# A change to a kernel

A Trainium2 kernel in raw Bass. Each change is traced through the code before it is run; then its result is given, and at the end why.

## The inputs

From the reference program:

~~~python
kernel_name = 'mk_gps_d1_gnn_r8_2c2545'
~~~

The reference program's inputs, by name, type and shape:

~~~text
x: float32 [6250, 256]
src: int32 [106250]
dst: int32 [106250]
L0_gnn_W0_0: float32 [256, 512]
L0_gnn_b0_0: float32 [512]
L0_gnn_W1_0: float32 [256, 512]
L0_gnn_b1_0: float32 [512]
L0_gnn_W0_1: float32 [512, 256]
L0_gnn_b0_1: float32 [256]
L0_gnn_W1_1: float32 [512, 256]
L0_gnn_b1_1: float32 [256]
L0_mix_Wq: float32 [256, 256]
L0_mix_bq: float32 [256]
L0_mix_Wk: float32 [256, 256]
L0_mix_bk: float32 [256]
L0_mix_Wv: float32 [256, 256]
L0_mix_bv: float32 [256]
L0_mix_Wfc: float32 [256, 256]
L0_mix_bfc: float32 [256]
L0_ffn_Wg: float32 [256, 8]
L0_ffn_bg: float32 [8]
L0_ffn_bias: float32 [8]
L0_ffn_W1: float32 [8, 256, 512]
L0_ffn_b1: float32 [8, 512]
L0_ffn_W2: float32 [8, 512, 256]
L0_ffn_b2: float32 [8, 256]
~~~

## The kernel

This version passes the check below. Parts that the changes do not touch are left out, as marked.

~~~python
import concourse.bass as bass
from concourse import mybir
from contextlib import ExitStack
F32, F16, I32 = mybir.dt.float32, mybir.dt.float16, mybir.dt.int32
U32, BF16 = mybir.dt.uint32, mybir.dt.bfloat16
ALU, ACT, AX = mybir.AluOpType, mybir.ActivationFunctionType, mybir.AxisListType
RADD = bass.bass_isa.ReduceOp.add
P = 128
N, D, F, EXPERTS, HEADS = 6250, 256, 512, 8, 8
EDGES = 106250
T = -(-N // P)
LAST = N - (T - 1) * P
# ... lines 13 to 20 left out
RB = 10
DA, DB, DJ = 8, 16, 13
ABLK = T + 1
STORE = ((0, 5), (5, 9), (9, 13))
TC = T + 3
QB = 4
Q = TC // QB
LEAD = 3
S = 2048.0
W = 7
HALF = ((0, 4), (4, 3))
OVROW = T * P
BLK = 256
NBLK = (2 * N + EXPERTS * (BLK - 1)) // BLK
REG = -(-(N + BLK) // BLK) * BLK
# ... lines 36 to 41 stand in the diff
def gps_layer(nc, io):
    ctx = ExitStack()
    with ctx:
        ctx.enter_context(nc.allow_non_contiguous_dma(reason="bias columns"))
        def sb(name, shape, dt=F32):
            return ctx.enter_context(nc.sbuf_tensor(name, shape, dt))
        def sem(name):
            return ctx.enter_context(nc.semaphore(name))
        feat_dram = nc.dram_tensor("feat_dram", [(T + 1) * P, 2 * D], F16).ap()
        sum_dram = nc.dram_tensor("sum_dram", [(T + 2) * P, 2 * D], F32).ap()
        a_dram = nc.dram_tensor("a_dram", [T, P, ABLK * P], F16).ap()
        ends_dram = nc.dram_tensor("ends_dram", [2, P, E], I32).ap()
        w_dram = nc.dram_tensor("w_dram", [EXPERTS, P, 8 * F], F16).ap()
        rows_dram = nc.dram_tensor("rows_dram", [ROWS, ROWW // 2], F32).ap()
        xT_dram = nc.dram_tensor("xT_dram", [T * P, D], F32).ap()
        RW = sb("RW", [P, 2 * 8 * F + T * 2 * D], F16)
# ... lines 58 to 60 left out
        R3h = R3[:, :].bitcast(F16)
        class Words:
            def __init__(self):
                self.at = 0
            def i32(self, n):
                self.at += n
                assert self.at <= T * D, self.at
                return R3i[:, self.at - n:self.at]
            def f32(self, n):
                self.at += n
                assert self.at <= T * D, self.at
                return R3[:, self.at - n:self.at]
            def f16(self, n):
                n = -(-n // 2)
                self.at += n
                assert self.at <= T * D, self.at
                return R3h[:, 2 * (self.at - n):2 * self.at]
# ... lines 78 to 83 left out
        key1 = wr.f16(T * CAP)
        key2, ends = (wr.f16(T * CAP * 2).rearrange("p (c k) -> p c k", k=2) for _ in range(2))
# ... lines 86 to 88 left out
        same = wr.f16(PACK * CAP * CAP)
        ahead = wr.f16(PACK * CAP * CAP)
        wr.at = at_pairs
        below = wr.f16(T * NS)
        sampI = wr.i32(NS)
        sampF = wr.f16(NS)
        cntS = wr.f16(U)
        cntF = wr.f32(T)
        wr.at = at_pairs
        cover = wr.f16(T * TC)
        wr.at = 0
        digitI = wr.i32((T + 1) * TC)
        TT = sb("TT", [P, (T + 1) * TC], F16)
        TU = sb("TU", [P, (T + 1) * TC], F16)
        iotaR = sb("iotaR", [P, P], F16)
        iotaU = sb("iotaU", [P, U], F16)
        tiles = sb("tiles", [P, T])
        back = sb("back", [P, T])
        half = sb("half", [P, 1])
        earlier = sb("earlier", [P, CAP * CAP], F16)
        flip = sb("flip", [P, P], F16)
# ... lines 110 to 114 left out
        digitA = sb("digitA", [P, DA], F16)
        digitB = sb("digitB", [P, DB], F16)
        samej = sb("samej", [P, DJ * DB], F16)
        stepA = sb("stepA", [P, DA], F16)
        sameb = sb("sameb", [P, DB], F16)
# ... lines 120 to 122 left out
        stepT = sb("stepT", [P, DA], F16)
        iotaB = sb("iotaB", [P, P], F16)
        keys = [sb(f"keys{i}", [P, TC, 2], F16) for i in range(2)]
        ident16 = sb("ident16", [P, P], F16)
        ident = sb("ident", [P, P])
        zeros16 = sb("zeros16", [P, P], F16)
        neg4 = sb("neg4", [P, 4, P], F16)
        ones = sb("ones", [P, P])
# ... lines 131 to 135 left out
        bhs = sb("bhs", [P, 4])
        zb = sb("zb", [P, D])
        Ms = sb("Ms", [P, 2, D])
        degF = sb("degF", [P, T])
        rd1 = sb("rd1", [P, T])
        rd2 = sb("rd2", [P, T])
        sums = sb("sums", [P, 4])
        iota8 = sb("iota8", [P, 8])
        zeros32 = sb("zeros32", [P, ROWW // 2])
        toks = sb("toks", [P, T])
        turns = sb("turns", [P, NBLK])
        cred = sb("cred", [P, 2])
        iscA = sb("iscA", [P, EXPERTS])
        csA = sb("csA", [P, EXPERTS])
        b1A = sb("b1A", [P, EXPERTS * 4])
# ... lines 151 to 156 stand in the diff
        smalli = small[:, :].bitcast(I32)
        vals = small[:, 16:19]
        hsc, csc = small[:, 48:49], small[:, 49:50]
        unsc, ysc = small[:, 54:55], small[:, 55:56]
        sbh = small[:, 60:64]
        BIG = 17330
        big = sb("big", [P, BIG])
        bigh = big[:, :].bitcast(F16)
        bigi = big[:, :].bitcast(I32)
        def BB(q):
            return q % 4 if q < 12 else 4
        def blocks(q):
            return QB if q < Q - 1 else 2
        def Y4(i):
            return 4 + (i % 3 if i < 6 else 3)
        banks = [ctx.enter_context(nc.psum_tensor(f"bank{i}", [P, 512], F32)) for i in range(8)]
        bank0h = banks[0][:, :].bitcast(F16)
        class Space:
            def __init__(self, at=0):
                self.at = at
            def f32(self, *shape):
# ... lines 178 to 182 left out
                assert self.at <= BIG, self.at
                return ap
            def f16(self, *shape):
                n = 1
                for s in shape:
                    n *= s
                ap = bigh[:, 2 * self.at:2 * self.at + n]
                self.at += -(-n // 2)
                assert self.at <= BIG, self.at
                return ap
            def i32(self, *shape):
# ... lines 194 to 198 left out
                assert self.at <= BIG, self.at
                return ap
        sp1 = Space()
        OH = [sp1.f16(CAP * U) for _ in range(2)]
        at_L = sp1.at
        V = [sp1.f16(CAP * 2 * U) for _ in range(3)]
        R1 = [sp1.f16(CAP * P) for _ in range(2)]
        at_T = at_L + 4 * 2 * D
        sqs = big[:, at_T:at_T + 1024]
        base = [sp1.f16(U) for _ in range(2)]
        prod = sp1.f16(CAP * U)
        held = sp1.f32(CAP)
        rank2 = sp1.f16(CAP * 2).rearrange("p (c k) -> p c k", k=2)
        A12 = sp1.f16(2 * T * U).rearrange("p (k n) -> p k n", k=2)
# ... lines 213 to 221 left out
        assert sp2.at <= at_T
# ... lines 223 to 229 left out
        OT = [sp3b.f16(P * QB).rearrange("p (b m) -> p b m", b=QB) for _ in range(Q)]
        OU = [sp3b.f16(P * QB).rearrange("p (b m) -> p b m", b=QB) for _ in range(Q)]
        at_ab = 2 * sp3b.at
        Ab = [sp3b.f16(QB * P) for _ in range(Q)]
# ... lines 234 to 241 left out
        xrow = [sp3b.f16(ROWW) for _ in range(2)]
        xtg = sp3b.f16(2 * D)
        pick = [sp3b.f32(2 * 8).rearrange("p (k n) -> p k n", k=2) for _ in range(2)]
        oneh = [sp3b.f16(8) for _ in range(2)]
        seen = sp3b.f16(8)
# ... lines 247 to 256 left out
        gpart = sp3b.f16(2 * 24).bitcast(BF16).rearrange("p (k g n) -> p k g n", k=2, g=3)
        spo = Space(sp3b.at)
        oX = spo.f16(2 * D)
        oA = spo.f32(2 * D)
        oN = spo.f32(2 * D)
        oSel = spo.f16(P)
# ... lines 263 to 269 left out
        oHt, oHl = spd.f16(U), spd.f16(P)
        degT = spd.f32(P)
        spa = Space(spo.at)
        TTb = spa.f16((T + 1) * TC)
        oneA, oneB = spa.f16(TC * DA), spa.f16(TC * DB)
        keyb = spa.f16(TC * 2).rearrange("p (c k) -> p c k", k=2)
        assert spa.at <= spo.at + EXPERTS * D
        spz = Space(first_row)
        Z, Y = spz.f16(14 * DB), spz.f16(P)
        assert spz.at <= first_row + 2 * D
        sp4 = Space()
        hhi4, hlo4 = (sp4.f16(4 * W * P).rearrange("p (f n) -> p f n", f=4) for _ in range(2))
        h4 = [sp4.f32(4 * P) for _ in range(4)]
        WcP = [sp4.f16(4 * 2 * D).rearrange("p (f n) -> p f n", f=4) for _ in range(2)]
        xT4 = [sp4.f32(W * D) for _ in range(2)]
        ylo = sp4.f32(D)
        wraw = sp4.f32(4 * F)
        wsq = sp4.f32(2 * F)
        wout = sp4.f16(8 * F)
        braw = sp4.f32(4)
        sq3, nr3, nv3 = sp4.f32(3), sp4.f32(3), sp4.f32(3)
        ex3, cl3 = sp4.i32(3), sp4.f32(3)
# ... lines 292 to 301 stand in the diff
        yg = [sp5.f32(2 * D).rearrange("p (j n) -> p j n", j=2) for _ in range(2)]
        gates = sp5.f32(NBLK * 2 * GATE)
        wt = [sp5.f32(2) for _ in range(2)]
        to = [sp5.i32(2) for _ in range(2)]
        sp6 = Space()
        nbf, endf, dltf = (sp6.f32(8) for _ in range(3))
        cnti, nbi = sp6.i32(8), sp6.i32(8)
        tri8 = sp6.f32(8 * 8).rearrange("p (a b) -> p a b", a=8)
        past = sp6.f32(NBLK * 8).rearrange("p (b e) -> p b e", e=8)
        jump = sp6.f32(NBLK * 8).rearrange("p (b e) -> p b e", e=8)
        expf, rowf, row2, need, alike = (sp6.f32(NBLK) for _ in range(5))
        assert sp5.at <= first_row and sp6.at <= first_row, (sp5.at, sp6.at, first_row)
        TOP = BIG - (4 * NBLK + 8 + 8 + 8 * 8 + NBLK + 8 * 5 + 24 + 8 + 2 * P // 2 + 16)
        spt = Space(TOP)
        rowI, expI, padI, needI, clearI = spt.i32(NBLK), spt.i32(NBLK), spt.i32(8), spt.i32(NBLK), spt.i32(NBLK)
# ... lines 317 to 322 left out
        iotab = spt.f32(NBLK)
        base8 = spt.f32(8)
        lower, ones16 = spt.f16(P), spt.f16(P)
        assert spt.at <= BIG
        for s in (sp3b, spo, sp5, sp6):
            assert s.at <= TOP, (s.at, TOP)
        for s in (sp1, sp4):
            assert s.at <= lasting, (s.at, lasting)
        assert spo.at + EXPERTS * D <= TOP, (spo.at, TOP)
        bankh = [b[:, :].bitcast(F16) for b in banks]
        def w1(e, part, k, f):
            return RW[:, bass.ds(e * (8 * F) + (part * 2 * F + k * F + f * P), P)]
# ... lines 335 to 404 left out
        s_hr = sem("s_hr")
        s_hl = sem("s_hl")
        s_yp = sem("s_yp")
        s_yh = sem("s_yh")
        s_zc = sem("s_zc")
        s_yl = sem("s_yl")
# ... lines 411 to 425 left out
        s_l2 = sem("s_l2")
        s_lp = sem("s_lp")
        s_lr = sem("s_lr")
        s_we = sem("s_we")
        s_wg = sem("s_wg")
        s_gv = sem("s_gv")
        s_gp = sem("s_gp")
        s_lv = sem("s_lv")
        s_le = sem("s_le")
        s_g2 = sem("s_g2")
        s_oneh = sem("s_oneh")
        s_prefix = sem("s_prefix")
        s_slot2 = sem("s_slot2")
        s_cr = sem("s_cr")
        s_sx = [sem(f"s_sx{i}") for i in range(2)]
# ... lines 441 to 449 stand in the diff
        s_dp = sem("s_dp")
        s_da = sem("s_da")
        s_yg = sem("s_yg")
        s_sum = [sem(f"s_sum{i}") for i in range(2)]
        s_x2 = sem("s_x2")
        block = ctx.enter_context(nc.Block())
        @block.sync
        def _(sp):
            sp.wait_ge(s_start, 1)
            zrows = zeros32[:, :].rearrange("p (a c) -> p a c", a=1).to_broadcast([P, 2, ROWW // 2])
            v = io["dst"][0:(P - 1) * E].rearrange("(p c) -> p c", c=E)
            sp.dma_start(eD[0:112, 0:E], v[0:112, :]).then_inc(s_edges, 16)
            sp.dma_start(eD[112:127, 0:E], v[112:127, :]).then_inc(s_edges, 16)
            sp.dma_start(eD[127:128, 0:LASTE],
                         io["dst"][(P - 1) * E:EDGES].rearrange("(a n) -> a n", a=1)).then_inc(s_edges, 16)
            sp.dma_start(xin[0], io["x"][0:P, :]).then_inc(s_x[0], 16)
            sp.dma_start(xin[1], io["x"][P:2 * P, :]).then_inc(s_x[1], 16)
            def stretch(t):
# ... lines 468 to 470 left out
                r = sp.value_load(winI[0:1, t:t + 1], min_val=0, max_val=EDGES - WIN)
# ... lines 472 to 506 left out
            sp.dma_start(rows_dram[SPARE_ROW:ROWS, :].rearrange("(p j) c -> p j c", j=2), zrows).then_inc(s_pad, 16)
            with sp.Fori(0, T) as t:
# ... lines 509 to 513 left out
            def load4(g, par):
                rows4 = xT_dram[g * (W * P):(g + 1) * (W * P), :] if isinstance(g, int) else \
                    xT_dram[bass.ds(g * (W * P), W * P), :]
                sp.dma_start(xT4[par].rearrange("p (t c) -> p t c", t=W),
# ... lines 518 to 523 left out
            with sp.Fori(1, T // W // 2) as k:
                for par in range(2):
                    sp.wait_ge(s_yp, k * (2 * W) + par * W)
                    load4(2 * k + par, par)
            sp.wait_ge(s_yp, T - W)
            load4(T // W - 1, 0)
            sp.wait_ge(s_yp, W + T)
            sp.wait_ge(s_wst, 16 * EXPERTS)
            sp.wait_ge(s_yl, 1 + T)
# ... lines 533 to 535 left out
            def load_a(t, par, free=None):
                if free is not None:
                    sp.wait_ge(s_ap[1], free)
                for h, (n0, n1) in enumerate(((0, 6 * QB * P), (6 * QB * P, ABLK * P))):
                    rows_a = a_dram[t, :, n0:n1] if isinstance(t, int) else \
# ... lines 541 to 555 left out
            with sp.Fori(0, T // 2 - 1) as k:
                for i in range(2):
                    t = 2 * k + i + 1
                    load_a(t + 1, i, t)
                    rows_x(t)
            load_a(T - 1, 0, T - 2)
            rows_x(T - 2)
            sp.wait_ge(s_xrf, T)
            sp.dma_start(xres[0:LAST, :], io["x"][(T - 1) * P:N, :]).then_inc(s_xr, 16)
            sp.dma_start(io["out"][(T - 2) * P:(T - 1) * P, :], R3[:, (T - 2) * D:(T - 1) * D]).then_inc(s_x2, 16)
            sp.wait_ge(s_xrf, T + 1)
            sp.dma_start(io["out"][(T - 1) * P:N, :], R3[0:LAST, (T - 1) * D:T * D]).then_inc(s_x2, 16)
            sp.wait_ge(s_tab, 1)
            for e in range(EXPERTS):
                r = sp.value_load(padI[0:1, e:e + 1], min_val=0, max_val=SPARE_ROW - BLK)
                sp.dma_start(rows_dram[bass.ds(r, BLK), :].rearrange("(p j) c -> p j c", j=2), zrows)\
                  .then_inc(s_pad, 16)
# ... lines 573 to 591 stand in the diff
            allow = dict(allow_small_or_imprecise_dtypes=True)
            nc.gpsimd.iota(zrow[:, :], [[0, 1]], base=OVROW, channel_multiplier=1, **allow)
            nc.gpsimd.iota(iotaR[:, :], [[1, P]], base=0, channel_multiplier=0, **allow)
            nc.gpsimd.iota(iotaU[:, :], [[1, U]], base=0, channel_multiplier=0, **allow)
            nc.gpsimd.iota(turns[:, :], [[32, NBLK // 2], [32, 2]], base=0, channel_multiplier=0, **allow)
            nc.gpsimd.iota(toks[:, :], [[-P, T]], base=N, channel_multiplier=-1, **allow)
            nc.gpsimd.iota(tiles[:, :], [[1, T]], base=0, channel_multiplier=0, **allow)
            nc.gpsimd.iota(back[:, :], [[-1, T]], base=T, channel_multiplier=0, **allow)
            nc.gpsimd.iota(digitA[:, :], [[DB, DA]], base=0, channel_multiplier=0, **allow)
            nc.gpsimd.iota(digitB[:, :], [[1, DB]], base=0, channel_multiplier=0, **allow)
            nc.gpsimd.iota(lane[:, :], [[0, 1]], base=0, channel_multiplier=1)
            nc.gpsimd.memset(samej[:, :], 1.0)
            nc.gpsimd.memset(ones16, 1.0)
            nc.gpsimd.memset(earlier[:, :], 1.0)
            nc.gpsimd.memset(flip[:, :], 0.0)
# ... lines 607 to 627 left out
            nc.gpsimd.memset(ident16[:, :], 0.0)
            nc.gpsimd.memset(ones[:, :], 1.0)
# ... lines 630 to 633 left out
            nc.gpsimd.iota(iotab, [[1, NBLK]], base=0, channel_multiplier=0, **allow)
# ... lines 635 to 638 left out
            for m in (ident, ident16):
# ... lines 640 to 653 left out
            def wait(s, n):
                pool.drain()
                pool.wait_ge(s, n)
                nc.gpsimd.tensor_tensor(pwait[:, 0:1], ones[:, 0:1], ones[:, 0:1], ALU.add)
            def overflow(L):
                if L == 0:
# ... lines 660 to 666 left out
                    wait(s_ends, 96)
                pool.dma_start(feat_dram[0:T * P, :].rearrange("(t p) c -> p t c", p=P),
                               R2[:, :].rearrange("p (t c) -> p t c", t=T)).then_inc(s_of[L], 16)
                pool.dma_start(feat_dram[T * P:(T + 1) * P, :], zeros32[:, 0:D].bitcast(F16)).then_inc(s_of[L], 16)
# ... lines 671 to 674 left out
                wait(s_of[L], 64)
                with pool.Fori(0, E) as c:
                    for i in range(2):
# ... lines 678 to 680 left out
                        wait(s_oi[L], m * 16 + 16)
                        wait(s_oj[L], m * 16 + 16)
# ... lines 683 to 686 left out
                        wait(s_o5v[L], m + 1)
                        pool.indirect_dma_start(out=sum_dram, out_offset=bass.IndirectOffsetOnAxis(ap=ow, axis=0),
                                                in_=oN, in_offset=None).then_inc(s_os[L], 16)
                        wait(s_os[L], m * 16 + 16)
                with pool.Fori(0, T) as t:
                    pool.dma_start(oA, sum_dram[bass.ds(t * P, P), :]).then_inc(s_ol[L], 16)
                    wait(s_o6[L], t + 1)
            lacking = pool.value_load(flag[0:1, 0:1])
# ... lines 695 to 700 left out
            def expert(e, first):
                if not first:
                    wait(s_wst, e * 16)
# ... lines 704 to 712 left out
                wait(s_wq, e + 1)
                nc.gpsimd.partition_all_reduce(nr3, sq3, P, RADD).then_inc(s_wr, 1)
                wait(s_wh, e + 1)
                wait(s_wo, e + 1)
# ... lines 717 to 719 left out
            with pool.Fori(1, EXPERTS) as e:
                expert(e, False)
            pool.wait_ge(s_yl, 1 + T)
# ... lines 723 to 728 left out
                pool.dma_start(RW[:, e * 8 * F:(e + 1) * 8 * F], w_dram[e, :, :]).then_inc(s_we, 16)
            pool.wait_ge(s_yp, W + T)
            for e in range(2):
                weights(e)
            def scatter(t, par, rows=P):
                wait(s_slot2, t + 1)
                for k in range(2):
                    pool.indirect_dma_start(
                        out=rows_dram, out_offset=bass.IndirectOffsetOnAxis(ap=slot2[par][0:rows, k:k + 1], axis=0),
                        in_=xrow[par].bitcast(F32)[0:rows, :], in_offset=None).then_inc(s_sx[par], 16)
            with pool.Fori(0, T // 2) as k:
                scatter(2 * k, 0)
                scatter(2 * k + 1, 1)
            scatter(T - 1, 0, LAST)
            pool.wait_ge(s_ap[1], T)
# ... lines 744 to 767 stand in the diff
        def _(dve):
            v = nc.vector
            v.memset(eD[:, LASTE:E], OVROW).then_inc(s_start, 1)
            v.memset(small[:, 2:3], 0.0).then_inc(s_xtc, 1)
            v.memset(small[:, 13:14], 0.0).then_inc(s_st[0], 16)
            v.memset(small[:, 14:15], 0.0).then_inc(s_st[1], 16)
            v.memset(small[:, 46:47], 0.0).then_inc(s_st[2], 16)
            v.memset(small[:, 3:4], 0.0).then_inc(s_ac, 1)
            v.memset(small[:, 4:5], 0.0).then_inc(s_an[0], 1)
            v.memset(small[:, 5:6], 0.0).then_inc(s_an[1], 1)
            v.memset(small[:, 6:7], 0.0).then_inc(s_zc, 3)
            v.memset(small[:, 7:8], 0.0).then_inc(s_xrf, 1)
            v.memset(small[:, 8:9], 0.0).then_inc(s_da, 2)
            v.memset(small[:, 9:10], 0.0).then_inc(s_us, 4)
            v.memset(small[:, 59:60], 0.0).then_inc(s_cr, 1)
# ... lines 783 to 797 left out
            v.tensor_scalar(half[:, :], zrow[:, :], float(OVROW + P // 2), None, ALU.is_ge)
# ... lines 799 to 822 left out
            def prepare(g):
# ... lines 824 to 841 left out
                v.scalar_tensor_tensor(out=tile(movF), in0=tile(ownF), scalar=half[:, 0:1],
# ... lines 843 to 1026 left out
            def digits(t):
                v.tensor_scalar(keyb, deep(TTb[:, bass.ds(t * TC, TC)], [P, TC, 2]), 1.0, None, ALU.mult)
                dve.drain()
                if not isinstance(t, int):
# ... lines 1031 to 1118 left out
            def filed2(t, par):
                head = xrow[par].bitcast(F32)[:, D:D + GATE]
# ... lines 1121 to 1134 left out
            def tables():
                dve.wait_ge(s_prefix, T + 1)
                v.tensor_scalar(cnti, banks[6][:, CNT:CNT + 8], float(BLK - 1), None, ALU.add)
# ... lines 1138 to 1144 left out
                v.tensor_scalar(dltf, nbf, -float(BLK), float(REG), ALU.mult, ALU.add)
# ... lines 1146 to 1148 left out
                v.tensor_tensor(past, deep(iotab, [P, NBLK, 8]), wide(endf, [P, NBLK, 8]), ALU.is_ge)
                dve.drain()
                v.tensor_tensor(jump, past, wide(dltf, [P, NBLK, 8]), ALU.mult)
# ... lines 1152 to 1154 left out
                v.tensor_scalar(need, expf, 2.0, 1.0, ALU.min, ALU.add)
                v.memset(alike[:, 0:1], 0.0)
                v.tensor_tensor(alike[:, 1:NBLK], expf[:, 1:NBLK], expf[:, 0:NBLK - 1], ALU.is_equal)
                v.tensor_scalar(expI, expf, float(EXPERTS - 1), None, ALU.min)
                dve.drain()
                v.scalar_tensor_tensor(out=row2, in0=iotab, scalar=float(BLK), in1=rowf, op0=ALU.mult, op1=ALU.add)
                dve.drain()
                v.scalar_tensor_tensor(out=clearI, in0=alike, scalar=-32.0, in1=turns[:, :], op0=ALU.mult, op1=ALU.add)
                v.tensor_scalar(needI, need, 16.0, None, ALU.mult)
                v.tensor_scalar(rowI, row2, float(SPARE_ROW), None, ALU.min)
                dve.drain()
                v.memset(small[:, 59:60], 0.0).then_inc(s_tab, 1)
            def overflow(L, rd):
                with dve.Fori(0, E) as c:
# ... lines 1169 to 1210 left out
                with dve.Fori(0, T) as t:
# ... lines 1212 to 1221 left out
            lacking = dve.value_load(flag[0:1, 0:1])
# ... lines 1223 to 1243 left out
            with dve.Fori(1, T) as t:
# ... lines 1245 to 1248 left out
            def tile4(n, i):
# ... lines 1250 to 1253 left out
                dve.wait_ge(s_yl, n + 1)
                v.scalar_tensor_tensor(out=ylo, in0=bank[:, 0:D], scalar=ysc, in1=R2[:, bass.ds(n * 2 * D, D)],
                                       op0=ALU.mult, op1=ALU.subtract).then_inc(s_zc, 1)
            def low4(g):
                for h, (t0, tn) in enumerate(HALF):
                    for f in range(4):
                        dve.wait_ge(s_hr, g * 8 + 4 * h + f + 5)
# ... lines 1261 to 1297 left out
            with dve.Fori(0, T // W) as g:
                low4(g)
                for i in range(W):
                    tile4(g * W + i, i)
# ... lines 1302 to 1317 left out
            dve.wait_ge(s_yp, W + T)
            dve.wait_ge(s_yl, 1 + T)
# ... lines 1320 to 1340 left out
            with dve.Fori(1, T // 2) as k:
# ... lines 1342 to 1344 left out
            slots2(T - 2, 1)
            low2(T - 1, 0)
            filed2(T - 2, 1)
            logits2(T - 1, 0, LAST)
            slots2(T - 1, 0)
            filed2(T - 1, 0)
            dve.drain()
            v.memset(small[:, 57:58], 0.0).then_inc(s_oneh, 1)
            tables()
            def split5(b, par):
                dve.wait_ge(s_dp, b + 1)
                for h in range(2):
                    dve.wait_ge(s_ua, b * 2 + (4 + h + 1))
                    sl = slice(h * 2 * BLK, (h + 1) * 2 * BLK)
                    v.tensor_copy(hhi[par][:, sl], h32[par][:, sl])
# ... lines 1360 to 1368 stand in the diff
                v.tensor_scalar(to[par], gates[:, bass.ds(b * (2 * GATE), GATE + 1)][:, 0:GATE + 1:GATE],
                                -1.0, float(N), ALU.mult, ALU.add)
                v.tensor_scalar(wt[par], gates[:, bass.ds(b * (2 * GATE) + e + 1, GATE + 1)][:, 0:GATE + 1:GATE],
                                1.0, None, ALU.mult)
                dve.wait_ge(s_dp, b + 3)
                v.scalar_tensor_tensor(out=y5[par].rearrange("p (j n) -> p j n", j=2),
                                       in0=banks[6 + par][:, :].rearrange("p (j n) -> p j n", j=2),
                                       scalar=csA[:, bass.ds(e, 1)],
                                       in1=b2b[:, bass.ds(e, 1), :].to_broadcast([P, 2, D]),
# ... lines 1378 to 1399 stand in the diff
                act.wait_ge(s_before, t + 1)
                if t >= 2:
                    act.wait_ge(s_rank, t - 1)
                a.activation(base[t % 2], banks[t % 2][:, 0:U], ACT.Copy).then_inc(s_base, 1)
            def table1(t):
                act.wait_ge(s_filed, t + 1)
                a.activation(A12[:, :, t * U:(t + 1) * U],
                             banks[2 + t % 2][:, 0:2 * U].rearrange("p (u k) -> p k u", k=2), ACT.Copy)\
                 .then_inc(s_table, 1)
            def place1(t):
                act.wait_ge(s_xt, t + 2)
                if t >= 2:
                    act.wait_ge(s_xT[t % 2], 16 * (t // 2))
                a.activation(xst[t % 2], banks[5][:, 0:D], ACT.Copy).then_inc(s_xtc, 1)
            def deviation1(t):
# ... lines 1415 to 1420 left out
                a.activation(sums[:, 1:2], sums[:, 0:1], ACT.Copy, scale=-1.0 / D)
# ... lines 1422 to 1432 left out
            def parts1(t):
                normal1(t)
                a.activation(R2[:, bass.ds(t * 2 * D, D)], xs[:, 0:D], ACT.Copy, scale=S).then_inc(s_xhi, 1)
# ... lines 1436 to 1439 left out
                a.activation(R2[:, bass.ds(t * 2 * D + D, D)], xlo, ACT.Copy, scale=S).then_inc(s_xlo, 1)
# ... lines 1441 to 1455 left out
            a.activation(cred[:, 1:2], ones[:, 0:1], ACT.Copy).then_inc(s_sq, 1)
            act.wait_ge(s_sp, 1)
            a.activation(small[:, 40:45], banks[3][:, 0:5], ACT.Sqrt).then_inc(s_sr, 1)
            def evac(t, q):
# ... lines 1460 to 1466 left out
                a.activation(Ab[q][:, 0:n], banks[BB(q)][:, 0:n], ACT.Copy).then_inc(s_ab, 1)
            def copy(L, t, bank):
                act.wait_ge(s_ap[L], t + 1 if L else (t + 1) * Q + Q)
                act.wait_ge(s_an[L], t + 1)
                a.activation(aggr, bank[:, :], ACT.Copy).then_inc(s_ag[L], 1)
# ... lines 1472 to 1474 left out
            def high2(t, par, half):
                act.wait_ge(s_n2, t + 1)
                if half is not None:
                    act.wait_ge(s_sx[par], half * 32)
                a.activation(xrow[par][:, 0:D], x2n, ACT.Copy, scale=S).then_inc(s_h2, 1)
            def turned2(t):
                act.wait_ge(s_t2, t + 1)
                a.activation(xtg, bankh[6][:, 0:2 * D], ACT.Copy).then_inc(s_g2, 1)
# ... lines 1483 to 1495 left out
            def aggregate(L):
# ... lines 1497 to 1500 left out
                if L == 0:
                    with act.Fori(0, T // 2) as k:
                        iterate(0, 2 * k + 1, None, banks[7])
                        iterate(0, 2 * k + 2, None, banks[5])
                else:
                    iterate(1, 1, (0, 0, None), banks[7])
                    iterate(1, 2, (1, 1, None), banks[5])
                    with act.Fori(1, T // 2) as k:
# ... lines 1509 to 1515 left out
            def squares(e):
# ... lines 1517 to 1523 left out
                a.activation(cred[:, 1:2], ones[:, 0:1], ACT.Copy).then_inc(s_wq, 1)
# ... lines 1525 to 1528 left out
            def highs(e):
                act.wait_ge(s_wc, e + 1)
                sf = sc6.bitcast(F32)
                for j in range(2):
                    last = a.activation(wout[:, 2 * j * 2 * F:(2 * j + 1) * 2 * F], wraw[:, j * 2 * F:(j + 1) * 2 * F],
                                        ACT.Copy, scale=sf[:, j:j + 1])
# ... lines 1535 to 1537 left out
            a.activation(WcP[0], Wc[:, :, :], ACT.Copy, scale=csc).then_inc(s_ch, 1)
# ... lines 1539 to 1541 left out
            with act.Fori(0, T // W) as g:
                for h, (t0, tn) in enumerate(HALF):
                    for f in range(4):
                        j = 4 * h + f
                        act.wait_ge(s_hp, g * 8 + j + 1)
                        if j == 0:
                            act.wait_ge(s_yp, g * W + W)
                        act.wait_ge(s_hl, g * 8 + j + 1)
                        a.activation(hhi4[:, f, t0 * P:(t0 + tn) * P], banks[f][:, 0:tn * P], ACT.Relu,
                                     bias=sbh[:, f:f + 1], scale=hsc)
                        a.activation(h4[f][:, 0:tn * P], banks[f][:, 0:tn * P], ACT.Relu,
                                     bias=sbh[:, f:f + 1], scale=hsc).then_inc(s_hr, 1)
                for i in range(W):
                    n = g * W + i
                    act.wait_ge(s_yp, n + 1 + W)
                    a.activation(R2[:, bass.ds(n * 2 * D, D)],
                                 banks[Y4(i)][:, 0:D], ACT.Copy, scale=ysc).then_inc(s_yh, 1)
                    act.wait_ge(s_zc, n + 4)
                    a.activation(R2[:, bass.ds(n * 2 * D + D, D)], ylo, ACT.Copy, scale=S).then_inc(s_yl, 1)
                    if i == 0:
                        squares(g + 1)
                    if i == 2:
                        norms(g + 1)
                    if i == 4:
# ... lines 1566 to 1576 stand in the diff
                    if f % 2 == 0:
                        act.wait_ge(s_up, b * 2 + (4 + f // 2 + 1))
                        act.wait_ge(s_us, b * 2 + (f // 2 + 1))
                    last = a.activation(h32[par][:, f * BLK:(f + 1) * BLK],
                                 banks[2 * par + f // 2][:, (f % 2) * BLK:(f % 2 + 1) * BLK], ACT.Relu,
                                 bias=b1A[:, bass.ds(e * 4 + f, 1)], scale=iscA[:, bass.ds(e, 1)])
                    if f % 2 == 1:
                        last.then_inc(s_ua, 1)
            act.wait_ge(s_tab, 1)
            def gate5(b, par):
                act.wait_ge(s_da, b + 3)
# ... lines 1588 to 1605 stand in the diff
                gate5(b, b % 2)
        @block.tensor
        def _(pe):
# ... lines 1609 to 1615 stand in the diff
            def before1(t, par):
                pe.wait_ge(s_oh, t + 1)
                if t >= 2:
                    pe.wait_ge(s_base, t - 1)
                for c in range(CAP):
                    last = mm(banks[par][:, 0:U], lower, OH[par][:, c * U:(c + 1) * U], start=(c == 0), stop=(c == CAP - 1))
                last.then_inc(s_before, 1)
            def file1(t, par):
                pe.wait_ge(s_val, t + 1)
                pe.wait_ge(s_rank, t + 1)
                if t >= 2:
                    pe.wait_ge(s_table, t - 1)
                for c in range(CAP):
                    last = mm(banks[2 + par][:, 0:2 * U], R1[par][:, c * P:(c + 1) * P],
                              V[t % 3][:, c * 2 * U:(c + 1) * 2 * U], start=(c == 0), stop=(c == CAP - 1))
# ... lines 1631 to 1658 left out
            mm(banks[4][:, 0:1], ones[:, :], small[:, 56:57], start=True, stop=True).then_inc(s_fp, 1)
# ... lines 1660 to 1703 left out
            mm(banks[4][:, 0:D], ones[0:1, :], rows[0:1, ZB, :], start=True, stop=True).then_inc(s_pm, 1)
            pe.wait_ge(s_sq, 1)
            mm(banks[3][:, 0:5], ones[:, :], small[:, 35:40], start=True, stop=True).then_inc(s_sp, 1)
# ... lines 1707 to 1709 left out
            lacking = pe.value_load(flag[0:1, 0:1])
            def overflow(L):
                if L == 0:
                    mm(banks[2][0:T, 0:P], zeros16[:, 0:T], zeros16[:, :], start=True, stop=False)
                with pe.Fori(0, E) as c:
# ... lines 1715 to 1743 left out
            def hist(t):
                pe.wait_ge(s_hvec, 4 * t + 1)
                if not isinstance(t, int):
# ... lines 1747 to 1761 left out
            def transposed(t):
                pe.wait_ge(s_an[0], t + 2)
                if isinstance(t, int):
# ... lines 1765 to 1770 left out
            def transposed2(t, par):
# ... lines 1772 to 1774 left out
                for c in range(4):
                    last = nc.tensor.transpose(bankh[6][:, c * P:(c + 1) * P], xrow[par][:, c * P:(c + 1) * P],
                                               ident16[:, :])
# ... lines 1778 to 1804 left out
            def tile2(t, par, half, last, before, bank):
                pe.wait_ge(s_ag[1], t + 1)
                for q in range(Q):
                    if q in (0, 6):
                        pe.wait_ge(s_A[par][q // 6], half * 16 + 16)
# ... lines 1810 to 1818 left out
            def tiles1():
                tile1(0, banks[5], False)
                with pe.Fori(0, T // 2) as k:
                    tile1(2 * k + 1, banks[7])
                    tile1(2 * k + 2, banks[5])
            def tiles2():
# ... lines 1825 to 1828 left out
                with pe.Fori(1, T // 2) as k:
# ... lines 1830 to 1843 left out
            def hidden(g, par, need):
                pe.wait_ge(s_x4[par], need)
                for h, (t0, tn) in enumerate(HALF):
                    xv = xT4[par][:, t0 * D:(t0 + tn) * D].rearrange("p (t k n) -> p t k n", t=tn, k=2)
                    av = R3[:, bass.ds(g * (W * D) + t0 * D, tn * D)].rearrange("p (t k n) -> p t k n", t=tn, k=2)
                    for f in range(4):
                        j = 4 * h + f
                        pe.wait_ge(s_hr, g * 8 + j + 1)
# ... lines 1852 to 1858 left out
                for i in range(W):
                    n = g * W + i
# ... lines 1861 to 1864 left out
                    for f in range(4):
                        for n2, (hp, wp) in enumerate(((hhi4, 0), (hhi4, 1), (hlo4, 0))):
                            mm(o[:, :], hp[:, f, i * P:(i + 1) * P], WcP[wp][:, f, :],
# ... lines 1868 to 1871 left out
                    last.then_inc(s_yp, 1)
            with pe.Fori(0, T // W // 2) as k2:
                for par in range(2):
                    hidden(2 * k2 + par, par, 16 * k2 + 16)
            hidden(T // W - 1, 0, 16 * (T // W // 2 + 1))
            pe.wait_ge(s_yl, 1 + T)
            pe.wait_ge(s_zc, 3 + T)
            with pe.If(lacking > 0):
                overflow(1)
            pe.wait_ge(s_gs, 1)
            pe.wait_ge(s_gv, 1)
            mm(banks[7][:, 0:8], ones[0:1, :], grows[0:1, 2, :], start=True, stop=True).then_inc(s_gp, 1)
            tiles2()
            before2(T - 2, 1)
            transposed2(T - 1, 0)
            gate(T - 1)
            before2(T - 1, 0)
            pe.wait_ge(s_oneh, T + 1)
            mm(banks[6][:, CNT:CNT + 8], ones16, seen, start=True, stop=True).then_inc(s_prefix, 1)
# ... lines 1891 to 1907 stand in the diff
                    o = banks[2 * par + f // 2][:, (f % 2) * BLK:(f % 2 + 1) * BLK]
# ... lines 1909 to 1915 stand in the diff
            def down5(b, par):
                e = pe.value_load(expI[0:1, bass.ds(b, 1)], min_val=0, max_val=EXPERTS - 1)
                pe.wait_ge(s_us, b * 2 + 6)
                pe.wait_ge(s_da, b + 1)
                for j in range(2):
                    n = 0
                    for f in range(4):
                        for hp, wp in ((hhi, 0), (hhi, 1), (hlo, 0)):
                            last = mm(banks[6 + par][:, j * D:(j + 1) * D],
                                      hp[par][:, f * BLK + j * P:f * BLK + (j + 1) * P], w2(e, wp, f),
# ... lines 1926 to 1940 stand in the diff
        "L0_gnn_b0_1", "L0_gnn_W1_1", "L0_gnn_b1_1", "L0_mix_Wq", "L0_mix_bq", "L0_mix_Wk", "L0_mix_bk",
        "L0_mix_Wv", "L0_mix_bv", "L0_mix_Wfc", "L0_mix_bfc", "L0_ffn_Wg", "L0_ffn_bg", "L0_ffn_bias",
        "L0_ffn_W1", "L0_ffn_b1", "L0_ffn_W2", "L0_ffn_b2"]
def kernel(**inputs):
    import numpy as _np
    import concourse.bacc as _bacc
    from concourse import mybir as _mybir
    from concourse.bass_utils import run_bass_kernel_spmd as _run
    nc = _bacc.Bacc("TRN2", target_bir_lowering=False, num_devices=1)
    arrays, io = {}, {}
    for name in _INS:
        a = _np.ascontiguousarray(inputs[name])
        arrays[f"in_{name}_dram"] = a
        io[name] = nc.dram_tensor(f"in_{name}_dram", a.shape, _mybir.dt.from_np(a.dtype), kind="ExternalInput").ap()
    io["out"] = nc.dram_tensor("out_dram", (N, D), _mybir.dt.float32, kind="ExternalOutput").ap()
# ... lines 1956 to 1958 left out
~~~

## The check

Each version is built for the chip and then run in the instruction-level simulator with its race detector on. The run must end, and the outputs must be finite and agree with the reference within bounds. A version can fail by a data race, a semaphore race, a deadlock, NaN or inf, wrong values, a read of memory that it has not written, or a refusal by the build. The simulator fills memory that was never written with NaN and refuses most reads of bytes that still belong to an earlier tile.

## Change 1, to the kernel above

~~~diff
--- before.py
+++ after.py
@@ -36,6 +36,7 @@
 SPARE_ROW = EXPERTS * REG
 ROWS = SPARE_ROW + BLK
 GATE = 9
+LOADS = 5 * 16
 ROWW = 2 * D + 2 * GATE
 CNT = 300
 EPS = 1e-5
@@ -151,6 +152,7 @@
         zrow = sb("zrow", [P, 1])
         flag = sb("flag", [P, 1], I32)
         pwait = sb("pwait", [P, 1])
+        clear = sb("clear", [P, NBLK])
         offs = sb("offs", [P, 1])
         rstd = sb("rstd", [P, 1])
         small = sb("small", [P, 64])
@@ -292,10 +294,7 @@
         ab6, sc6 = sp4.i32(6), sp4.i32(6)
         b2b = big[:, spo.at:spo.at + EXPERTS * D].rearrange("p (e n) -> p e n", e=EXPERTS)
         sp5 = Space()
-        xbr = [sp5.f16(2 * ROWW) for _ in range(2)]
-        xb5 = [r.rearrange("p (j n) -> p j n", j=2) for r in xbr]
-        xbg = [r.bitcast(F32).rearrange("p (j n) -> p j n", j=2)[:, :, D:D + GATE] for r in xbr]
-        xt5 = [sp5.f16(4 * BLK).rearrange("p (c n) -> p c n", c=4) for _ in range(2)]
+        xt5 = [sp5.f16(4 * BLK).rearrange("p (c n) -> p c n", c=4) for _ in range(4)]
         h32 = [sp5.f32(4 * BLK) for _ in range(2)]
         hhi, hlo = ([sp5.f16(4 * BLK) for _ in range(2)] for _ in range(2))
         y5 = [sp5.f32(2 * D) for _ in range(2)]
@@ -441,9 +440,7 @@
         s_tab = sem("s_tab")
         s_pad = sem("s_pad")
         s_b2 = sem("s_b2")
-        s_xb = [sem(f"s_xb{i}") for i in range(2)]
-        s_tx = sem("s_tx")
-        s_xc = sem("s_xc")
+        s_xb = [sem(f"s_xb{i}") for i in range(4)]
         s_up = sem("s_up")
         s_ua = sem("s_ua")
         s_us = sem("s_us")
@@ -573,19 +570,21 @@
             sp.wait_ge(s_sx[0], 32 * ((T + 1) // 2))
             sp.wait_ge(s_sx[1], 32 * (T // 2))
             sp.wait_ge(s_pad, 16 * (1 + EXPERTS))
-            def load5(b, par):
-                sp.wait_ge(s_xc, b + 1)
-                n = sp.value_load(needI[0:1, bass.ds(b, 1)], min_val=16, max_val=48)
-                r = sp.value_load(rowI[0:1, bass.ds(b, 1)], min_val=0, max_val=SPARE_ROW)
+            def load5(b):
+                n = sp.value_load(needI[0:1, b:b + 1], min_val=16, max_val=48)
+                r = sp.value_load(rowI[0:1, b:b + 1], min_val=0, max_val=SPARE_ROW)
                 sp.wait_ge(s_we, n)
-                sp.dma_start(xbr[par].bitcast(F32),
-                             rows_dram[bass.ds(r, BLK), :].rearrange("(p j) c -> p (j c)", j=2))\
-                  .then_inc(s_xb[par], 16)
-            for b in range(4):
-                load5(b, b % 2)
-            with sp.Fori(2, NBLK // 2) as k:
-                for par in range(2):
-                    load5(2 * k + par, par)
+                if b >= 4:
+                    sp.wait_ge(s_up, 2 * (b - 4) + 6)
+                for c in range(4):
+                    sp.dma_start_transpose(out=xt5[b % 4][:, c, :],
+                                           in_=rows_dram.bitcast(F16)[bass.ds(r, BLK), c * P:(c + 1) * P])\
+                      .then_inc(s_xb[b % 4], 16)
+                sp.dma_start(gates[:, b * 2 * GATE:(b + 1) * 2 * GATE].rearrange("p (j n) -> p j n", j=2),
+                             rows_dram[bass.ds(r, BLK), D:D + GATE].rearrange("(j p) n -> p j n", j=2))\
+                  .then_inc(s_xb[b % 4], 16)
+            for b in range(NBLK):
+                load5(b)
             sp.wait_ge(s_x2, 16 * T)
         @block.gpsimd
         def _(pool):
@@ -744,24 +743,21 @@
             pool.dma_start(RW[:, 2 * 8 * F:EXPERTS * 8 * F].rearrange("p (e c) -> p e c", c=8 * F),
                            w_dram[2:EXPERTS, :, :].rearrange("e p c -> p e c")).then_inc(s_we, 16)
             def returned(b, par):
-                static = isinstance(b, int)
-                wait(s_yg, b + 3)
-                if not static:
-                    n = pool.value_load(clearI[0:1, bass.ds(b, 1)], min_val=32, max_val=16 * NBLK)
-                    wait(s_sum[1 - par], n)
+                if b >= 4:
+                    n = pool.value_load(clearI[0:1, b:b + 1], min_val=32, max_val=16 * NBLK)
+                    pool.wait_ge(s_sum[1 - par], n)
+                    nc.gpsimd.tensor_tensor(clear[:, b:b + 1], ones[:, 0:1], ones[:, 0:1], ALU.add)
                 elif b:
-                    wait(s_sum[1 - par], 32 * ((b + 1) // 2))
+                    pool.wait_ge(s_sum[1 - par], 32 * ((b + 1) // 2))
+                pool.wait_ge(s_yg, b + 3)
                 for j in range(2):
                     pool.indirect_dma_start(
                         out=io["out"], out_offset=bass.IndirectOffsetOnAxis(ap=to[par][:, j:j + 1], axis=0),
                         in_=yg[par][:, j, :], in_offset=None, bounds_check=N - 1, oob_is_err=False,
                         compute_op=ALU.add).then_inc(s_sum[par], 16)
             pool.wait_ge(s_x2, 16 * T)
-            for b in range(4):
+            for b in range(NBLK):
                 returned(b, b % 2)
-            with pool.Fori(2, NBLK // 2) as k:
-                for par in range(2):
-                    returned(2 * k + par, par)
             for i in range(2):
                 pool.wait_ge(s_sum[i], 16 * NBLK)
         @block.vector
@@ -1360,9 +1356,9 @@
                     dve.drain()
                     v.tensor_tensor(hlo[par][:, sl], h32[par][:, sl], hhi[par][:, sl], ALU.subtract)\
                      .then_inc(s_us, 1)
-            def leave5(b, par, times):
+            def leave5(b, par, times, i4, need):
                 e = dve.value_load(expI[0:1, bass.ds(b, 1)], min_val=0, max_val=EXPERTS - 1)
-                dve.wait_ge(s_xc, b + 3)
+                dve.wait_ge(s_xb[i4], need)
                 dve.wait_ge(s_yg, b + 1)
                 if not isinstance(times, int) or times:
                     dve.wait_ge(s_sum[par], 32 * times)
@@ -1378,22 +1374,23 @@
                                        op0=ALU.mult, op1=ALU.add).then_inc(s_da, 1)
             dve.wait_ge(s_b2, 16)
             split5(0, 0)
-            for b in range(2):
-                split5(b + 1, 1 - b)
-                leave5(b, b, 0)
-            with dve.Fori(1, NBLK // 2 - 1) as k:
-                for par in range(2):
-                    split5(2 * k + par + 1, 1 - par)
-                    leave5(2 * k + par, par, k)
-            split5(NBLK - 1, 1)
-            leave5(NBLK - 2, 0, NBLK // 2 - 1)
-            leave5(NBLK - 1, 1, NBLK // 2 - 1)
+            for b in range(4):
+                split5(b + 1, (b + 1) % 2)
+                leave5(b, b % 2, b // 2, b, LOADS)
+            with dve.Fori(1, NBLK // 4 - 1) as k:
+                for i in range(4):
+                    split5(4 * k + i + 1, (i + 1) % 2)
+                    leave5(4 * k + i, i % 2, 2 * k + i // 2, i, LOADS * k + LOADS)
+            for b in range(NBLK - 4, NBLK):
+                if b < NBLK - 1:
+                    split5(b + 1, (b + 1) % 2)
+                leave5(b, b % 2, b // 2, b % 4, LOADS * (NBLK // 4))
         @block.scalar
         def _(act):
             a = nc.scalar
             act.wait_ge(s_const, 2)
             for n, c in ((1, s_xlo), (4, s_ab), (2, s_ag[0]), (2, s_ag[1]),
-                         (4, s_hr), (1, s_yl), (4, s_ua), (2, s_xc), (2, s_yg)):
+                         (4, s_hr), (1, s_yl), (4, s_ua), (2, s_yg)):
                 a.activation(cred[:, 0:1], ones[:, 0:1], ACT.Copy).then_inc(c, n)
                 act.drain()
             def base1(t):
@@ -1566,11 +1563,6 @@
                         highs(g + 1)
             act.wait_ge(s_yp, W + T)
             aggregate(1)
-            def turn5(b, par):
-                act.wait_ge(s_tx, b + 3)
-                act.wait_ge(s_up, b * 2 + 2)
-                a.activation(gates[:, bass.ds(b * (2 * GATE), 2 * GATE)].rearrange("p (j n) -> p j n", j=2), xbg[par], ACT.Copy)
-                a.activation(xt5[par].rearrange("p c n -> p (c n)"), bankh[4 + par][:, :], ACT.Copy).then_inc(s_xc, 1)
             def relu5(b, par):
                 e = act.value_load(expI[0:1, bass.ds(b, 1)], min_val=0, max_val=EXPERTS - 1)
                 for f in range(4):
@@ -1588,18 +1580,14 @@
                 for j in range(2):
                     last = a.activation(yg[par][:, j, :], y5[par][:, j * D:(j + 1) * D], ACT.Copy, scale=wt[par][:, j:j + 1])
                 last.then_inc(s_yg, 1)
-            turn5(0, 0)
-            turn5(1, 1)
             relu5(0, 0)
             for b in range(2):
                 relu5(b + 1, 1 - b)
-                turn5(b + 2, b)
                 if b:
                     gate5(0, 0)
             with act.Fori(1, NBLK // 2 - 1) as k:
                 for par in range(2):
                     relu5(2 * k + par + 1, 1 - par)
-                    turn5(2 * k + par + 2, par)
                     gate5(2 * k + par - 1, 1 - par)
             relu5(NBLK - 1, 1)
             for b in range(NBLK - 3, NBLK):
@@ -1609,7 +1597,7 @@
             mm = nc.tensor.matmul
             pe.wait_ge(s_const, 2)
             for n, c in ((1, s_xt), (Q, s_bl), (Q, s_ap[0]),
-                         (W, s_yp), (2, s_dp), (2, s_tx), (4, s_up)):
+                         (W, s_yp), (2, s_dp), (4, s_up)):
                 mm(banks[6][:, 0:P], zeros16[:, :], zeros16[:, :], start=True, stop=True).then_inc(c, n)
             for h in range(2):
                 mm(banks[6 + h][:, :], zeros16[:, :], zeros16[:, 0:1].to_broadcast([P, 512]), start=True, stop=False)
@@ -1891,17 +1879,9 @@
             pe.wait_ge(s_ag[1], 2 + T)
             pe.wait_ge(s_lr, 1 + T)
             pe.wait_ge(s_tab, 1)
-            def turned5(b, par, half):
-                pe.wait_ge(s_xb[par], half * 16 + 16)
-                pe.wait_ge(s_xc, b + 1)
-                for c in range(4):
-                    for j in range(2):
-                        last = nc.tensor.transpose(bankh[4 + par][:, (2 * c + j) * P:(2 * c + j + 1) * P],
-                                                   xb5[par][:, j, c * P:(c + 1) * P], ident16[:, :])
-                last.then_inc(s_tx, 1)
-            def up5(b, par):
+            def up5(b, par, i4, need):
                 e = pe.value_load(expI[0:1, bass.ds(b, 1)], min_val=0, max_val=EXPERTS - 1)
-                pe.wait_ge(s_xc, b + 3)
+                pe.wait_ge(s_xb[i4], need)
                 for f in range(4):
                     if f % 2 == 0:
                         pe.wait_ge(s_ua, b * 2 + (f // 2 + 1))
@@ -1909,7 +1889,7 @@
                     n = 0
                     for k in range(2):
                         for wp, xp in ((0, 0), (0, 1), (1, 0)):
-                            last = mm(o, w1(e, wp, k, f), xt5[par][:, 2 * xp + k, :], start=(n == 0), stop=(n == 5))
+                            last = mm(o, w1(e, wp, k, f), xt5[i4][:, 2 * xp + k, :], start=(n == 0), stop=(n == 5))
                             n += 1
                     if f % 2 == 1:
                         last.then_inc(s_up, 1)
@@ -1926,15 +1906,16 @@
                                       start=(n == 0), stop=(n == 11))
                             n += 1
                 last.then_inc(s_dp, 1)
-            turned5(0, 0, 0)
-            turned5(1, 1, 0)
-            up5(0, 0)
-            with pe.Fori(0, NBLK // 2 - 1) as k:
-                for par in range(2):
-                    up5(2 * k + par + 1, 1 - par)
-                    turned5(2 * k + par + 2, par, k + 1)
-                    down5(2 * k + par, par)
-            up5(NBLK - 1, 1)
+            assert NBLK % 4 == 0
+            up5(0, 0, 0, LOADS)
+            with pe.Fori(0, NBLK // 4 - 1) as k:
+                for i in range(4):
+                    up5(4 * k + i + 1, (i + 1) % 2, (i + 1) % 4, LOADS * k + LOADS * ((i + 1) // 4 + 1))
+                    down5(4 * k + i, i % 2)
+            for b in range(NBLK - 4, NBLK - 2):
+                up5(b + 1, (b + 1) % 2, (b + 1) % 4, LOADS * ((b + 1) // 4 + 1))
+                down5(b, b % 2)
+            up5(NBLK - 1, 1, 3, LOADS * (NBLK // 4))
             down5(NBLK - 2, 0)
             down5(NBLK - 1, 1)
 _INS = ["x", "src", "dst", "L0_gnn_W0_0", "L0_gnn_b0_0", "L0_gnn_W1_0", "L0_gnn_b1_0", "L0_gnn_W0_1",
~~~

### Trace

**Step 1. Diff in order.**
- `LOADS = 80`; `clear` [P, NBLK] F32 in SBUF.
- sp5: `xbr`, `xb5` and `xbg` go; `xt5` grows from 2 to 4 slots.
- `s_xb` grows to 4; `s_tx` and `s_xc` go.
- SP `load5`: unrolled, four DMA transposes plus one gate DMA per block, all on `s_xb[b % 4]`.
- Pool `returned`: unrolled, waits reordered, `clear` written.
- DVE `leave5`: waits on `s_xb`; loops step by 4.
- ACT: `turn5` and the `s_xc` preset go.
- PE: `turned5` and the `s_tx` preset go; `up5` takes a slot and a need; banks 4 and 5 leave this phase.

**Step 2. Constants and space.** T = 49. NBLK = (12500 + 2040)//256 = 56, so `assert NBLK % 4 == 0` holds. REG = 6656, SPARE_ROW = 53248. In sp5, 2 x 530 = 1060 words go and 2 x 512 = 1024 come, so `sp5.at` falls by 36 words and its asserts still hold. `clear` adds 224 bytes per partition; the whole SBUF total cannot be formed from the printed lines.

**Step 3. Row order.** Is row order the same on all paths? The old load took row 2p+j into (p, j). The transpose of `rows_dram.bitcast(F16)[ds(r, BLK), c*P:(c+1)*P]` puts row n in column n, so column j*128+p is row j*128+p. `down5` takes lhsT columns `f*BLK + j*P` onward, so its output (p, j) is row j*128+p. The gates use `"(j p) n -> p j n"`, the same row. Chunk c is hi0, hi1, lo0, lo1, read as `2 * xp + k`. Gates sit at F32 columns 256..264, after 512 F16 values. Both orders agree.

**Step 4. Legality of the transpose.** The Trainium skill's DMA page asks for an SP or ACT queue, an SBUF destination, a 2-byte dtype, a partition dim that is a multiple of 16 and 32-byte SBUF alignment. Here: SP, SBUF, F16, 256 rows by 128 columns. Inside `big`, slots start at multiples of 2048 bytes and chunks at multiples of 512. The base address of `big` is not visible. The page's corruption hazard needs two transposing streams; every visible transposing DMA is on SP. Omitted lines cannot be judged.

**Step 5. Load semaphore counts.** Each block adds 5 x 16 = 80 to its slot. Block 0: `up5(0, 0, 0, 80)`. Loop k=0: i=0 gives block 1, slot 1, need 80; i=3 gives block 4, slot 0, need 160. Middle k=6, i=3: block 28, slot 0, need 640, its eighth use. Last k=12, i=3: block 52, need 1120. The tail does 53 and 54 with need 80*14 and then 55 in slot 3 with 1120. `down5` covers 0..51, 52, 53, 54, 55. Every need equals all increments up to that block.
Can a later load fill a missing part? `load5(b)` waits `s_up >= 2*(b-4)+6`. The preset is 4 and each block adds 2, so block b-4 leaves s_up at 4 + 2*(b-3) = 2b-2, and the wait value is also 2b-2. That `up5` had already waited for the full count of its slot, so no increment can stand in.

**Step 6. Slot reuse.** Is xt5 overwritten while read? The same wait means the last matmul of `up5(b-4)` has completed; matmuls complete in program order by the TensorE page of the Trainium skill. Gates have 18 private words per block and are never reused.

**Step 7. First writes over old data.** xt5 is words 0..2047 of `big`; sp6 holds the tables in words 0..1279. SP waits `s_tab, 1`, which DVE raises after a drain. Gates are words 8192..9199, now written by DMA instead of ACT, over memory of the aggregation phase. SP first waits for both full `s_sx` totals; the last scatter needs `s_slot2` of tile 48, which depends on that tile's aggregation and logits, and `xrow` reads are complete with `s_sx`. `s_xrf, T + 1` has passed too. The old aggregation data is dead by then.

**Step 8. Waits lost with turn5 and turned5.** `relu5(0,0)` writes h32 after `s_up >= 5`, that is after `up5(0)`, which followed `s_xb[0] >= 80` and so all of SP's waits. `up5` still waits on `s_ua` for its banks 0..3, and the weights are covered because SP passes `s_we, n` before the transposes. `down5` still waits on `s_us` and `s_da`. `split5` waits on `s_dp` and `s_ua`. Nothing printed waits on `s_xc` or `s_tx` any more.

**Step 9. DVE.** Head b=0..3: times 0,0,1,1, as the old 2k+par gave. Loop k=1..12 covers 4..51 with times 2k + i//2 and need 80(k+1); block 29 (k=7, i=1) gets times 14 and need 640. The tail 52..55 gets need 1120 and splits 53..55. Gates are read after `s_xb[i4]`. All blocks are split and left once.

**Step 10. Pool.** `value_load` of clearI now comes before the block's own `s_yg` wait. Is it read before DVE writes it? It occurs only for b >= 4, after block 3 waited `s_yg >= 6`, which depends on `leave5(3)`, after `tables()`. So it is written.
`turns[b]` = 32*((b+1)//2): 64 for b=4, 896 for b=55 = 16*NBLK. With `alike` it is 32 less; the minimum at b=4 is 32, in bounds. For b=5, s_sum[0] >= 96 is exactly blocks 0, 2, 4. If alike, 64 is enough: tokens of one expert are distinct, and block 4 was issued only after `leave5(4)` waited s_sum[0] >= 64, so its increments cannot stand in. Padding offsets are N, beyond `bounds_check=N - 1`.

**Step 11. Removed drain on Pool.** Does anything need it? Each `clear` column is written once, nothing reads it and `ones` is constant, so the tensor_tensor conflicts with nothing. `to` and `yg` are read after `s_yg >= b + 3`, directly before the DMAs. DVE rewrites `to[par]` only after `s_sum[par] >= 32*times`, the completion of b-2. No overlap is left by dropping the drain.

**Step 12. Progress.** Loads 0..3 need no s_up from this phase; load 4 needs up5(0), which needs load 0. DVE at b needs returned(b-2), which needs gate5(b-2) and sums of earlier blocks. ACT runs gate5(b-1) after relu5(b+1), which needs up5(b+1) and a split of b-1. No cycle appears.

**Step 13. Weighing.** No printed line gives a fault. The riskiest new access is the SP transpose into `xt5[b % 4]`, closed for reuse by `sp.wait_ge(s_up, 2 * (b - 4) + 6)` and for first use by the `s_tab` and `s_sx` waits. What remains open is acceptance of the transpose by the build: the base alignment of `big` and a source row pitch of 1060 bytes. The forecast is a pass.

Verdict before the run: it passes the check (chance of passing: 77 in 100).

### Result

The version passed the check.

## Why change 1 passed

A near version failed with a semaphore race:

~~~text
SemaphoreRace: SP (I-1314) increments semaphore 234:s_xb0 from 64 to 80 and is not ordered after PE (I-14653)'s wait for it >= 64, which can be met by SP (I-1222) (incremented it to 16), SP (I-1227) (incremented it to 32), SP (I-1232) (incremented it to 48), SP (I-1237) (incremented it to 64) and also by SP (I-1227) (incremented it to 32), SP (I-1232) (incremented it to 48), SP (I-1237) (incremented it to 64) and this update: on hardware the wait may pass after either.
~~~

From that version to this one (the hunks that bear on the fault; one other is left out):

~~~diff
--- before.py
+++ after.py
@@ -37,4 +37,5 @@
 ROWS = SPARE_ROW + BLK
 GATE = 9
+LOADS = 5 * 16
 ROWW = 2 * D + 2 * GATE
 CNT = 300
@@ -440,7 +441,5 @@
         s_pad = sem("s_pad")
         s_b2 = sem("s_b2")
-        s_xb = [sem(f"s_xb{i}") for i in range(2)]
-        s_tx = sem("s_tx")
-        s_xc = sem("s_xc")
+        s_xb = [sem(f"s_xb{i}") for i in range(4)]
         s_up = sem("s_up")
         s_ua = sem("s_ua")
@@ -581,8 +580,8 @@
                     sp.dma_start_transpose(out=xt5[b % 4][:, c, :],
                                            in_=rows_dram.bitcast(F16)[bass.ds(r, BLK), c * P:(c + 1) * P])\
-                      .then_inc(s_xb[b % 2], 16)
+                      .then_inc(s_xb[b % 4], 16)
                 sp.dma_start(gates[:, b * 2 * GATE:(b + 1) * 2 * GATE].rearrange("p (j n) -> p j n", j=2),
                              rows_dram[bass.ds(r, BLK), D:D + GATE].rearrange("(j p) n -> p j n", j=2))\
-                  .then_inc(s_xc, 16)
+                  .then_inc(s_xb[b % 4], 16)
             for b in range(NBLK):
                 load5(b)
@@ -1358,7 +1357,7 @@
                     v.tensor_tensor(hlo[par][:, sl], h32[par][:, sl], hhi[par][:, sl], ALU.subtract)\
                      .then_inc(s_us, 1)
-            def leave5(b, par, times):
+            def leave5(b, par, times, i4, need):
                 e = dve.value_load(expI[0:1, bass.ds(b, 1)], min_val=0, max_val=EXPERTS - 1)
-                dve.wait_ge(s_xc, 16 * b + 16)
+                dve.wait_ge(s_xb[i4], need)
                 dve.wait_ge(s_yg, b + 1)
                 if not isinstance(times, int) or times:
@@ -1882,5 +1882,5 @@
             def up5(b, par, i4, need):
                 e = pe.value_load(expI[0:1, bass.ds(b, 1)], min_val=0, max_val=EXPERTS - 1)
-                pe.wait_ge(s_xb[par], need)
+                pe.wait_ge(s_xb[i4], need)
                 for f in range(4):
                     if f % 2 == 0:
@@ -1908,13 +1908,13 @@
                 last.then_inc(s_dp, 1)
             assert NBLK % 4 == 0
-            up5(0, 0, 0, 64)
+            up5(0, 0, 0, LOADS)
             with pe.Fori(0, NBLK // 4 - 1) as k:
                 for i in range(4):
-                    up5(4 * k + i + 1, (i + 1) % 2, (i + 1) % 4, 128 * k + 64 * ((i + 1) // 2 + 1))
+                    up5(4 * k + i + 1, (i + 1) % 2, (i + 1) % 4, LOADS * k + LOADS * ((i + 1) // 4 + 1))
                     down5(4 * k + i, i % 2)
             for b in range(NBLK - 4, NBLK - 2):
-                up5(b + 1, (b + 1) % 2, (b + 1) % 4, 64 * ((b + 1) // 2 + 1))
+                up5(b + 1, (b + 1) % 2, (b + 1) % 4, LOADS * ((b + 1) // 4 + 1))
                 down5(b, b % 2)
-            up5(NBLK - 1, 1, 3, 64 * (NBLK // 2))
+            up5(NBLK - 1, 1, 3, LOADS * (NBLK // 4))
             down5(NBLK - 2, 0)
             down5(NBLK - 1, 1)
~~~

The easiest place to break is the completion count of a load. One `load5(b)` now issues five DMAs, and between blocks 0 to 3 SP waits only on `s_we`, for weights, never for a load to land.

The passing version gives each `xt5` slot its own semaphore: all five DMAs use `.then_inc(s_xb[b % 4], 16)`, and `up5` waits for 80 per use. The next user of that semaphore is block b+4. Its load first meets `sp.wait_ge(s_up, 2 * (b - 4) + 6)`, which passes only after `up5` of the slot's previous block, and that `up5` had waited for the full count.

The near version used `s_xb[b % 2]` over four slots. Blocks 0 and 2 shared s_xb0 with no wait for block 0's loads between them. PE's wait for 64 was meant for block 0's four transposes, I-1222, I-1227, I-1232 and I-1237. I-1314, likely block 2's first, takes the count from 64 to 80. Three of block 0's transposes plus I-1314 also make 64, so `up5(0, ...)` could read an unfinished chunk.

The rule comes from both the message and the Trainium skill's DMA page: two DMAs in flight on one semaphore can fill each other's count, so slots that are in flight together and waited for separately need their own. In the near version the gate DMAs of all blocks likewise shared `s_xc`; the message does not reach that.

The trace in hindsight. The forecast was right. Step 5 decided it, matching the wait value 2b-2 to the end of `up5(b-4)` and to its full-count wait.

Step 8 is false where it says "after `s_up >= 5`, that is after `up5(0)`": the preset is 4 and `up5(0)` raises to 5 and then 6, so 5 marks only its first two f blocks. The conclusion holds, since that half also follows the `s_xb[0]` wait.

Step 7's claim that the old aggregation data is dead rests partly on left-out lines, as does step 4 on other transposing DMAs. The result settles for the builder and simulator the open doubts of steps 2, 4 and 13: SBUF space, the base of `big`, and the 1060-byte pitch. It does not settle them for the chip.

To carry over. When loads are run further ahead over more buffer slots, check that no two loads in flight that are waited for separately share a completion semaphore, and that the wait before each slot's next load comes after the full-count wait of its previous use.
